# A change to a kernel

A Trainium2 kernel in Tile. Each change is traced through the code before it is run; then its result is given, and at the end why.

## The inputs

From the reference program:

~~~python
kernel_name = 'mk_prb_d1_jaxref_r4_db5d02'
~~~

The reference program's inputs, by name, type and shape:

~~~text
L0_attn_x: float32 [2, 2048, 256]
L0_attn_time_decay: float32 [256]
L0_attn_time_mix_k: float32 [1, 1, 256]
L0_attn_time_mix_v: float32 [1, 1, 256]
L0_attn_time_mix_r: float32 [1, 1, 256]
L0_attn_Wk: float32 [256, 256]
L0_attn_Wv: float32 [256, 256]
L0_attn_Wr: float32 [256, 256]
L0_attn_Wo: float32 [256, 256]
L0_attn_ln_g: float32 [256]
L0_attn_ln_b: float32 [256]
L0_ffn_W1: float32 [8, 256, 1024]
L0_ffn_b1: float32 [8, 1024]
L0_ffn_W2: float32 [8, 1024, 256]
L0_ffn_b2: float32 [8, 256]
L0_ffn_Wr: float32 [256, 8]
L0_ffn_br: float32 [8]
~~~

## The kernel

This version passes the check below.

~~~python
from contextlib import ExitStack
import concourse.bass as bass
import concourse.tile as tile
from concourse import mybir
from concourse.bass import ts
from concourse.masks import make_identity
from concourse._compat import with_exitstack
F32 = mybir.dt.float32
BF16 = mybir.dt.bfloat16
F16 = mybir.dt.float16
I32 = mybir.dt.int32
AF = mybir.ActivationFunctionType
ALU = mybir.AluOpType
AX = mybir.AxisListType
PSUM = bass.MemoryType.PSUM
DRAM = bass.MemoryType.DRAM
SP = mybir.EngineType.SP
LN_EPS = 1e-5
DEN_EPS = 1e-8
FLT_MAX = 3.4028234663852886e38
@with_exitstack
def rwkv_moe_block(
    ctx: ExitStack,
    tc: tile.TileContext,
    x: bass.AP,
    time_decay: bass.AP,
    time_mix_k: bass.AP,
    time_mix_v: bass.AP,
    time_mix_r: bass.AP,
    wkT: bass.AP,
    wvT: bass.AP,
    wrT: bass.AP,
    woT: bass.AP,
    ln_g: bass.AP,
    ln_b: bass.AP,
    w1: bass.AP,
    b1: bass.AP,
    w2: bass.AP,
    b2: bass.AP,
    w_router: bass.AP,
    b_router: bass.AP,
    out: bass.AP,
):
    nc = tc.nc
    P = 128
    B, T, C = x.shape
    E, _, H = w1.shape
    K = 2
    NC = C // P
    NH = H // P
    TB = 512
    NS = TB // P
    NTOK = B * T
    NB = NTOK // TB
    BPS = T // TB
    NT = NTOK // P
    NU = K * NT + E - 1
    NPAIR = K * NT // 2
    NSING = NU - 2 * NPAIR
    NRARE = 2
    NW = NPAIR + NSING
    KMAX = (NU + 1) // 2
    NFULL = -((E * (2 * P - 1) - K * NTOK) // (2 * P))
    ROW = C + 2 * E
    HT = NT // 2
    EW = 32
    x_rows = x.rearrange("b t d -> (b t) d")
    x_t = x.rearrange("b (n p) d -> p (b n) d", p=P)
    out_rows = out.rearrange("b t d -> (b t) d")
    out_t = out.rearrange("b (n p) d -> p (b n) d", p=P)
    const = ctx.enter_context(tc.tile_pool(name="const", bufs=1))
    dram = ctx.enter_context(tc.tile_pool(name="dram", bufs=1, space=DRAM))
    small = ctx.enter_context(tc.tile_pool(name="small", bufs=2))
    kvr_pool = ctx.enter_context(tc.tile_pool(name="kvr", bufs=NB // 2))
    ps_h = ctx.enter_context(tc.tile_pool(name="ps_h", bufs=2, space=PSUM))
    ps_y = ctx.enter_context(tc.tile_pool(name="ps_y", bufs=2, space=PSUM))
    ps_a = ctx.enter_context(tc.tile_pool(name="ps_a", bufs=2, space=PSUM))
    ps_t = ctx.enter_context(tc.tile_pool(name="ps_t", bufs=2, space=PSUM))
    table = dram.tile([NTOK, ROW], F32, name="table")
    acc = dram.tile([NTOK + 2 * P, C], F32, name="acc")
    rare = dram.tile([NTOK + 2 * P, C], F32, name="rare")
    table_t = table.rearrange("(n p) r -> p n r", p=P)
    rare_t = rare[0:NTOK, :].rearrange("(n p) d -> p n d", p=P)
    acc_t = acc[0:NTOK, :].rearrange("(n p) d -> p n d", p=P)
    projecting = ctx.enter_context(ExitStack())
    mixes = projecting.enter_context(tc.tile_pool(name="mixes", bufs=6))
    routing = ctx.enter_context(ExitStack())
    xa_pool = routing.enter_context(tc.tile_pool(name="xa", bufs=1))
    rout = routing.enter_context(tc.tile_pool(name="rout", bufs=1))
    fronts = routing.enter_context(ExitStack())
    rpool = fronts.enter_context(tc.tile_pool(name="rpool", bufs=2, side="right"))
    xts = []
    def load_x(b):
        t = rpool.tile([P, NS, C], F32, tag="x", bufs=NB - 1, name=f"x_{b}")
        if b:
            nc.sync.dma_start(t, x_t[:, ts(b, NS), :])
        else:
            for i in (slice(0, 1), slice(1, 2), slice(2, NS)):
                nc.sync.dma_start(t[:, i, :], x_t[:, i, :])
        xts.append(t)
    load_x(0)
    NV = 6
    n_rows = E * NH + NV * NC
    rows = rpool.tile([n_rows, P], F32, bufs=1, name="rows")
    vectors = (
        time_decay,
        time_mix_k.rearrange("a b c -> (a b c)"),
        time_mix_v.rearrange("a b c -> (a b c)"),
        time_mix_r.rearrange("a b c -> (a b c)"),
        ln_g,
        ln_b,
    )
    nc.scalar.dma_start(rows[0 : E * NH, :], b1.rearrange("e (c p) -> (e c) p", p=P))
    for i, v in enumerate(vectors):
        r0 = E * NH + i * NC
        nc.scalar.dma_start(rows[r0 : r0 + NC, :], v.rearrange("(c p) -> c p", p=P))
    wr_sb = const.tile([P, NC, EW], F32, name="wr_sb")
    nc.gpsimd.memset(wr_sb, 0.0)
    nc.scalar.dma_start(wr_sb[:, :, 0:E], w_router.rearrange("(c p) e -> p c e", p=P))
    br_bc = const.tile([P, E], F32, name="br_bc")
    nc.scalar.dma_start(br_bc, b_router.rearrange("(a e) -> a e", a=1).to_broadcast([P, E]))
    attn_w = []
    for b, (nm, src) in zip((4, 5, 6, NB), (("wk", wkT), ("wv", wvT), ("wr", wrT), ("wo", woT))):
        while len(xts) < b:
            load_x(len(xts))
        t = const.tile([P, NC, C], F32, name=nm)
        nc.sync.dma_start(t, src.rearrange("(c p) o -> p c o", p=P))
        attn_w.append(t)
    wk_sb, wv_sb, wrr_sb, wo_sb = attn_w
    ident = const.tile([P, P], F32, name="ident")
    make_identity(nc, ident)
    power = rout.tile([P, HT], F32, name="power")
    nc.vector.memset(power, -0.5)
    prio = rout.tile([P, NT, E], F32, name="prio")
    for e in range(E):
        nc.vector.memset(prio[:, :, e : e + 1], float(E - e))
    den_eps = const.tile([P, 1], F32, name="den_eps")
    nc.vector.memset(den_eps, DEN_EPS)
    ones = const.tile([P, P], BF16, name="ones")
    nc.vector.memset(ones, 1.0)
    restart = rout.tile([P, E, NT], F32, name="restart")
    nc.vector.memset(restart, 1.0)
    nc.vector.memset(restart[:, :, 0:1], 0.0)
    restart3 = rout.tile([P, 3, E], F32, name="restart3")
    nc.vector.memset(restart3, 1.0)
    nc.vector.memset(restart3[:, :, 0:1], 0.0)
    rr_all = rout.tile([P, NT], F32, name="rr_all")
    ve_all = rout.tile([P, NT], F32, name="ve_all")
    sd2 = const.tile([P, NT], F32, name="sd2")
    sps = [ps_y.tile([P, HT, EW], F32, tag="py", name=f"sp{h}") for h in range(2)]
    rrs, mrrs, xaTs = [None] * NB, [None] * NB, [None] * NB
    mvs = [None] * NB
    def mk(nm, shape):
        return rpool.tile(shape, F32, bufs=1, name=nm)
    def stats(b, i0=0, i1=NS):
        if i0 == 0:
            mvs[b] = (mk(f"st_{b}", [P, NS, 6]), mk(f"mv_{b}", [P, NS, 2]))
        st, mv = mvs[b]
        for i in range(i0, i1):
            nc.vector.bn_stats(st[:, i, :], xts[b][:, i, :])
            nc.vector.bn_aggr(mv[:, i, :], st[:, i, :])
        if i1 < NS:
            return
        mean, var = mv[:, :, 0], mv[:, :, 1]
        at = ts(b, NS)
        w = mk(f"w_{b}", [P, NS])
        nc.gpsimd.tensor_scalar(w, var, 1.0 + LN_EPS, LN_EPS * LN_EPS, ALU.mult, ALU.add)
        rrs[b] = rr_all[:, at]
        nc.gpsimd.tensor_tensor(rrs[b], w, power[:, 0:NS], ALU.pow)
        nc.gpsimd.tensor_scalar(ve_all[:, at], var, LN_EPS, 0.0, ALU.add, ALU.add)
        mrrs[b] = (mean, mk(f"mrr_{b}", [P, NS]))
    def divisors(half):
        at = slice(half * HT, (half + 1) * HT)
        nc.gpsimd.tensor_tensor(rs[:, at], ve_all[:, at], power, ALU.pow)
    def undivided():
        inv_rr = rt("inv_rr", (P, NT))
        nc.vector.reciprocal(inv_rr, rr_all)
        nc.vector.tensor_tensor(sd2, rs, inv_rr, ALU.mult)
    x2s = [None] * NB
    def normed(b):
        xt = xts[b]
        mean, mrr = mrrs[b]
        nc.vector.scalar_tensor_tensor(mrr, mean, -1.0, rrs[b], ALU.mult, ALU.mult)
        x2 = x2s[b] = rpool.tile([P, NS, C], F32, tag="x2", bufs=3, name=f"x2_{b}")
        for t in range(NS):
            r, m = rrs[b][:, t : t + 1], mrr[:, t : t + 1]
            if t:
                nc.vector.tensor_scalar(x2[:, t, :], xt[:, t, :], r, m, ALU.mult, ALU.add)
            else:
                nc.scalar.activation(x2[:, t, :], xt[:, t, :], AF.Identity, bias=m, scale=r)
        nc.sync.dma_start(table_t[:, ts(b, NS), 0:C], x2)
    x2Ts = [None] * NB
    def turned(b):
        x2 = x2s[b]
        x2T = x2Ts[b] = rpool.tile([P, NC, TB], F32, tag="x2T", name=f"x2T_{b}")
        xaT = xaTs[b] = xa_pool.tile([P, NC, TB + 1], F32, name=f"xaT_{b}")
        if b % BPS == 0:
            nc.gpsimd.memset(xaT[:, :, 0:1], 0.0)
        else:
            nc.gpsimd.tensor_copy(xaT[:, :, 0:1], xaTs[b - 1][:, :, TB : TB + 1])
        tps = []
        for c in range(NC):
            tp = ps_t.tile([P, TB], F32, tag="pt", name=f"tp_{b}_{c}")
            for t in range(NS):
                nc.tensor.transpose(tp[:, ts(t, P)], x2[:, t, ts(c, P)], ident)
            tps.append(tp)
            if b:
                nc.scalar.copy(x2T[:, c, :], tp)
            nc.scalar.activation(
                xaT[:, c, 1 : TB + 1], tp, AF.Identity, bias=vec(5, c), scale=vec(4, c)
            )
        if b == 0:
            for c in range(NC):
                nc.scalar.copy(x2T[:, c, :], tps[c])
    s8s = [None] * NB
    def scored(b):
        p8 = ps_a.tile([P, P], F32, tag="pa", name=f"p8_{b}")
        for c in range(NC):
            for t in range(NS):
                nc.tensor.matmul(
                    p8[t * EW : (t + 1) * EW, :], wr_sb[:, c, :], x2Ts[b][:, c, ts(t, P)],
                    start=(c == 0), stop=(c == NC - 1), skip_group_check=True,
                    tile_position=(0, t * EW),
                )
        s8s[b] = rpool.tile([P, P], F32, tag="s8", name=f"s8_{b}")
        nc.scalar.copy(s8s[b], p8)
    def routed(b):
        i = b * NS % HT
        sp = sps[b * NS // HT][:, i : i + NS, :]
        nc.tensor.transpose(sp.rearrange("p t e -> p (t e)"), s8s[b], ident)
    blends = [[] for _ in range(NB)]
    NDX = 3
    ahead = []
    def preparer():
        for b in range(NDX, NB):
            for i in range(3):
                m = mixes.tile([P, NC, TB], F32, tag="mix", name=f"mix{i}_{b}")
                for c in range(NC):
                    nc.scalar.activation(
                        m[:, c, :], xaTs[b][:, c, 0:TB], AF.Copy, scale=unmixed[:, i, c : c + 1]
                    )
                ahead.append(m)
                yield
    preparing = preparer()
    def prepare(n):
        for _ in range(n):
            next(preparing)
    def blender():
        for b in range(NB):
            now, last = xaTs[b][:, :, 1 : TB + 1], xaTs[b][:, :, 0:TB]
            if b < NDX:
                dx = mixes.tile([P, NC, TB], F32, tag="dx", bufs=1, name=f"dx_{b}")
                for c in (slice(0, 1), slice(1, NC)) if b == 0 else (slice(0, NC),):
                    nc.vector.tensor_tensor(dx[:, c, :], now[:, c, :], last[:, c, :], ALU.subtract)
            for i in range(3):
                if b < NDX:
                    m = mixes.tile([P, NC, TB], F32, tag="mix", name=f"mix{i}_{b}")
                    by, other = dx, last
                else:
                    m = ahead.pop(0)
                    by, other = now, m
                for c in range(NC):
                    nc.vector.scalar_tensor_tensor(
                        m[:, c, :], by[:, c, :], vec(1 + i, c), other[:, c, :],
                        ALU.mult, ALU.add,
                    )
                blends[b].append(m)
                yield
    blending = blender()
    def mix(n):
        for _ in range(n):
            next(blending)
    kvr = [None] * NB
    def pieces():
        for b in range(NB):
            pool = kvr_pool if b < NB // 2 else kvr_late
            kvr[b] = pool.tile([P, 3, NC, TB], F32, tag="kvr", name=f"kvr_{b}")
            for i, (w, f, sign) in enumerate(
                ((wk_sb, AF.Exp, 1.0), (wv_sb, AF.Copy, 1.0), (wrr_sb, AF.Exp, -1.0))
            ):
                for o in range(NC):
                    m = blends[b][i]
                    p = ps_a.tile([P, TB], F32, tag="pa", name=f"p{i}_{b}_{o}")
                    for c in range(NC):
                        nc.tensor.matmul(
                            p, w[:, c, ts(o, P)], m[:, c, :], start=(c == 0), stop=(c == NC - 1)
                        )
                    nc.scalar.activation(kvr[b][:, i, o, :], p, f, scale=sign)
                    yield
    projected = pieces()
    def some(n):
        for _ in range(n):
            next(projected)
    def rt(nm, shape=(P, NT, E), dtype=F32, tag=None):
        return rout.tile(list(shape), dtype, tag=tag or nm, name=nm)
    rs = rt("rs", (P, NT))
    score, rest, cand = rt("score"), rt("rest"), rt("cand")
    hot1, hot2 = rt("hot1"), rt("hot2")
    m1, m2, top = rt("m1", (P, NT)), rt("m2", (P, NT)), rt("top", (P, NT))
    hot = rt("hot", (P, E, NT), BF16)
    def bt(ap, n=NT):
        return ap.unsqueeze(2).to_broadcast([P, n, E])
    def be(ap):
        return ap.unsqueeze(2).to_broadcast([P, E, NT])
    def first_best(s, m, h):
        nc.vector.tensor_reduce(m, s, AX.X, ALU.max)
        nc.vector.tensor_tensor(cand, s, bt(m), ALU.is_equal)
        nc.vector.tensor_tensor(cand, cand, prio, ALU.mult)
        nc.vector.tensor_reduce(top, cand, AX.X, ALU.max)
        nc.vector.tensor_tensor(h, cand, bt(top), ALU.is_equal)
    def best_two():
        for half in range(2):
            t = slice(half * HT, (half + 1) * HT)
            nc.vector.tensor_tensor(
                score[:, t, :], sps[half][:, :, 0:E], bt(sd2[:, t], HT), ALU.mult
            )
        nc.vector.tensor_tensor(
            score, score, br_bc.unsqueeze(1).to_broadcast([P, NT, E]), ALU.add
        )
        nc.vector.tensor_scalar_max(score, score, 0.0)
        first_best(score, m1, hot1)
        flat = "p t e -> p (t e)"
        nc.vector.scalar_tensor_tensor(
            rest.rearrange(flat), hot1.rearrange(flat), -FLT_MAX, score.rearrange(flat),
            ALU.mult, ALU.add,
        )
        first_best(rest, m2, hot2)
        nc.vector.tensor_tensor(hot.rearrange("p e t -> p t e"), hot1, hot2, ALU.add)
    order = ctx.enter_context(tc.manual_schedule())
    idle = rpool.tile([P, TB], BF16, bufs=1, name="idle")
    nc.vector.memset(idle, 0.0)
    warm = ps_h.tile([P, TB], F32, tag="ph", name="warm")
    def keep_warm(n):
        for _ in range(n):
            nc.tensor.matmul(warm, idle[:, 0:P], idle, start=True, stop=True)
    keep_warm(13)
    stats(0)
    stats(1, 0, 2)
    normed(0)
    colp = ps_t.tile([P, n_rows], F32, tag="pt", name="colp")
    nc.tensor.transpose(colp, rows, ident[:n_rows, :n_rows])
    cols = const.tile([P, n_rows], F32, name="cols")
    nc.scalar.copy(cols, colp)
    b1cols = dram.tile([E, P, NH], F32, name="b1cols")
    def vec(i, c):
        j = E * NH + i * NC + c
        return cols[:, j : j + 1]
    td = const.tile([P, NC], F32, name="td")
    unmixed = const.tile([P, 3, NC], F32, name="unmixed")
    stats(1, 2, NS)
    keep_warm(4)
    turned(0)
    mix(1)
    upper = const.tile([P, P], BF16, name="upper")
    nc.gpsimd.memset(upper, 1.0)
    nc.gpsimd.affine_select(
        out=upper, in_=upper, compare_op=ALU.is_gt, fill=0.0, base=0,
        pattern=[[1, P]], channel_multiplier=-1,
    )
    def count(nm, n, dtype=F32, base=0, step=1, chan=0, pool=rout):
        t = pool.tile([P, n], dtype, name=nm)
        nc.gpsimd.iota(
            t, [[step, n]], base=base, channel_multiplier=chan,
            allow_small_or_imprecise_dtypes=True,
        )
        return t
    CH = 8
    def ramp(nm, n):
        t = rout.tile([P, n, 2], F16, name=nm)
        nc.gpsimd.iota(
            t, [[1, n], [0, 2]], base=0, channel_multiplier=0,
            allow_small_or_imprecise_dtypes=True,
        )
        return t
    lo_iota, hi_iota = ramp("lo_iota", P), ramp("hi_iota", NU)
    e_iota = count("e_iota", E)
    k_iota = count("k_iota", KMAX)
    u_iota = count("u_iota", NSING, base=2 * NPAIR)
    token = rout.tile([P, NT], F16, name="token")
    for i in range(2):
        nc.gpsimd.iota(
            token[:, i * HT : (i + 1) * HT], [[P, HT]], base=(-NTOK // 2, 1)[i],
            channel_multiplier=1, allow_small_or_imprecise_dtypes=True,
        )
    rest_row = rout.tile([P, NU], F32, name="rest_row")
    nc.gpsimd.iota(
        rest_row[:, 0 : NU - 1].rearrange("p (a b) -> p a b", b=2), [[0, NU // 2], [P, 2]],
        base=NTOK, channel_multiplier=1, allow_small_or_imprecise_dtypes=True,
    )
    nc.gpsimd.iota(
        rest_row[:, NU - 1 : NU], [[0, 1]], base=NTOK, channel_multiplier=1,
        allow_small_or_imprecise_dtypes=True,
    )
    less = rout.tile([P, NU], F32, name="less")
    nc.gpsimd.tensor_scalar(less, rest_row, float(-NTOK // 2), 0.0, ALU.add, ALU.add)
    zero = rpool.tile([P, C], F32, bufs=1, name="zero")
    nc.gpsimd.memset(zero, 0.0)
    normed(1)
    keep_warm(8)
    some(2)
    turned(1)
    nc.scalar.activation(td, cols[:, E * NH : E * NH + NC], AF.Exp)
    mix(2)
    some(2)
    scored(0)
    stats(2)
    stats(3)
    normed(2)
    some(1)
    routed(0)
    scored(1)
    turned(2)
    mix(1)
    some(1)
    routed(1)
    normed(3)
    mix(1)
    some(1)
    turned(3)
    scored(2)
    some(1)
    stats(4)
    mix(1)
    normed(4)
    some(1)
    routed(2)
    turned(4)
    scored(3)
    stats(5)
    stats(6)
    divisors(0)
    normed(5)
    some(1)
    routed(3)
    turned(5)
    some(1)
    scored(4)
    stats(7)
    normed(6)
    some(1)
    routed(4)
    turned(6)
    scored(5)
    normed(7)
    divisors(1)
    mix(1)
    some(1)
    routed(5)
    turned(7)
    scored(6)
    mix(2)
    nc.vector.tensor_scalar(
        unmixed.rearrange("p a c -> p (a c)"),
        cols[:, E * NH + NC : E * NH + 4 * NC], -1.0, 1.0, ALU.mult, ALU.add,
    )
    prepare(2)
    some(1)
    scored(7)
    routed(6)
    mix(1)
    some(1)
    routed(7)
    undivided()
    best_two()
    nc.sync.dma_start(
        b1cols.rearrange("e p h -> p e h"),
        cols[:, 0 : E * NH].rearrange("p (e h) -> p e h", e=E),
    )
    nc.sync.dma_start(acc[0:NTOK, :], x_rows)
    for i in range(2):
        nc.sync.dma_start(acc[NTOK + i * P : NTOK + (i + 1) * P, :], zero)
    fronts.close()
    kvr_late = ctx.enter_context(tc.tile_pool(name="kvr_late", bufs=NB // 2, side="right"))
    some(5)
    pre = ps_t.tile([P, 2, E * NT], F32, tag="pt", name="pre")
    hot_flat = hot.rearrange("p e t -> p (e t)")
    nc.tensor.matmul(pre[:, 0, :], upper, hot_flat, start=True, stop=True)
    nc.tensor.matmul(pre[:, 1, :], ones, hot_flat, start=True, stop=True)
    diff = rt("diff", (P, NT))
    nc.gpsimd.tensor_tensor(diff, m2, m1, ALU.subtract)
    e2 = rt("e2", (P, NT))
    nc.scalar.activation(e2, diff, AF.Exp)
    tot = rt("tot", (P, NT))
    nc.gpsimd.tensor_scalar(tot, e2, 1.0, 0.0, ALU.add, ALU.add)
    prepare(2)
    mix(3)
    some(4)
    cum = rt("cum", (P, E, NT))
    cum_flat = cum.rearrange("p e t -> p (e t)")
    nc.vector.tensor_tensor_scan(
        cum_flat, restart.rearrange("p e t -> p (e t)"), pre[:, 1, :], 0.0, ALU.mult, ALU.add
    )
    ni = rt("ni", (P, 3, E), I32)
    nc.vector.tensor_copy(ni[:, 0, :], cum[:, :, NT - 1])
    rank = rt("rank", (P, E, NT))
    rank_flat = rank.rearrange("p e t -> p (e t)")
    nc.vector.tensor_tensor(rank_flat, cum_flat, pre[:, 1, :], ALU.subtract)
    nc.vector.tensor_scalar(ni[:, 1, :], ni[:, 0, :], 8, None, ALU.logical_shift_right)
    nc.vector.tensor_scalar(ni[:, 2, :], ni[:, 0, :], 2 * P - 1, None, ALU.bitwise_and)
    nc.vector.tensor_tensor(rank_flat, rank_flat, pre[:, 0, :], ALU.add)
    fhs = rt("fhs", (P, 3, E))
    rem = rt("rem", (P, E))
    nc.vector.tensor_copy(fhs[:, 0, :], ni[:, 1, :])
    nc.vector.tensor_copy(rem, ni[:, 2, :])
    g1 = rt("g1", (P, NT))
    nc.vector.reciprocal(g1, tot)
    nc.vector.tensor_scalar(fhs[:, 1, :], rem, float(P + 1), None, ALU.is_ge)
    nc.vector.scalar_tensor_tensor(
        fhs[:, 2, :], rem, 1.0, fhs[:, 1, :], ALU.is_ge, ALU.subtract
    )
    fcum = rt("fcum", (P, 3, E))
    nc.vector.tensor_tensor_scan(
        fcum.rearrange("p a e -> p (a e)"), restart3.rearrange("p a e -> p (a e)"),
        fhs.rearrange("p a e -> p (a e)"), 0.0, ALU.mult, ALU.add,
    )
    fbef = rt("fbef", (P, 3, E))
    nc.vector.tensor_tensor(fbef, fcum, fhs, ALU.subtract)
    full = fcum[:, 0, E - 1 : E]
    base_h = rt("base_h", (P, E))
    nc.vector.tensor_scalar(base_h, fbef[:, 1, :], full, float(2 * P), ALU.add, ALU.mult)
    pairs = rt("pairs", (P, 1))
    nc.vector.tensor_tensor(pairs, full, fcum[:, 1, E - 1 : E], ALU.add)
    pairs_p = rt("pairs_p", (P, 1))
    nc.vector.tensor_scalar(pairs_p, pairs, float(P), None, ALU.mult)
    at_s = rt("at_s", (P, E))
    nc.vector.tensor_scalar(at_s, fbef[:, 2, :], pairs, float(P), ALU.add, ALU.mult)
    base_s = rt("base_s", (P, E))
    nc.vector.tensor_scalar(base_s, at_s, float(NPAIR * P), pairs_p, ALU.min, ALU.max)
    nc.vector.tensor_tensor(base_s, base_s, at_s, ALU.add)
    base_f = rt("base_f", (P, E))
    nc.vector.tensor_scalar(base_f, fbef[:, 0, :], float(2 * P), None, ALU.mult)
    thr = rt("thr", (P, E))
    nc.vector.tensor_scalar(thr, fhs[:, 0, :], float(2 * P), None, ALU.mult)
    nc.vector.tensor_tensor(base_h, base_h, base_s, ALU.subtract)
    nc.vector.tensor_tensor(base_h, base_h, fhs[:, 1, :], ALU.mult)
    nc.vector.tensor_tensor(base_h, base_h, base_s, ALU.add)
    delta = rt("delta", (P, E))
    nc.vector.scalar_tensor_tensor(
        delta, fcum[:, 0, :], float(-2 * P), base_h, ALU.mult, ALU.add
    )
    prepare(2)
    mix(1)
    some(2)
    pos = rt("pos", (P, E, NT))
    nc.vector.tensor_tensor(pos, rank, be(thr), ALU.is_ge)
    nc.vector.tensor_tensor(pos, pos, be(delta), ALU.mult)
    nc.vector.tensor_tensor(pos, pos, rank, ALU.add)
    nc.vector.tensor_tensor(pos, pos, be(base_f), ALU.add)
    mix(1)
    some(2)
    prepare(2)
    g2 = rt("g2", (P, NT))
    nc.gpsimd.tensor_tensor(g2, e2, g1, ALU.mult)
    r1, r2 = rt("r1", tag="cum"), rt("r2", tag="rank")
    nc.gpsimd.tensor_tensor(r1, hot1, bt(g1), ALU.mult)
    nc.gpsimd.tensor_tensor(r2, hot2, bt(g2), ALU.mult)
    rw = rt("rw", (P, NT, 2 * E))
    nc.gpsimd.tensor_tensor(rw[:, :, 0:E], r2, r1, ALU.add)
    nc.gpsimd.tensor_copy(rw[:, :, E : 2 * E], bt(sd2))
    nc.sync.dma_start(table_t[:, :, C:ROW], rw)
    posk = rt("posk", (P, K, NT))
    for k, h in enumerate((hot1, hot2)):
        at = rt(f"at{k}", tag=("score", "rest")[k])
        nc.vector.tensor_tensor(at, pos.rearrange("p e t -> p t e"), h, ALU.mult)
        nc.vector.tensor_reduce(posk[:, k, :], at, AX.X, ALU.add)
    posi = rt("posi", (P, K * NT), I32)
    nc.vector.tensor_copy(posi, posk.rearrange("p k t -> p (k t)"))
    half = rt("half", (P, 2, K * NT), I32)
    nc.vector.tensor_scalar(half[:, 0, :], posi, P - 1, None, ALU.bitwise_and)
    nc.vector.tensor_scalar(half[:, 1, :], posi, 7, None, ALU.logical_shift_right)
    lohi = rt("lohi", (P, 2, K * NT), F16)
    nc.vector.tensor_copy(lohi, half)
    lo, hi = lohi[:, 0, :], lohi[:, 1, :]
    mix(1)
    some(2)
    whose_i = const.tile([P, NW], I32, name="whose_i")
    rarely = const.tile([P, 1], I32, name="rarely")
    mine = const.tile([P, NW, E], F32, name="mine")
    def holds(nm, places, limits):
        n, k = places.shape[1], limits.shape[1]
        c = rt(f"{nm}_c", (P, n, k))
        nc.vector.tensor_tensor(
            c, places.unsqueeze(2).to_broadcast([P, n, k]),
            limits.unsqueeze(1).to_broadcast([P, n, k]), ALU.is_ge,
        )
        r = rt(f"{nm}_r", (P, n))
        nc.vector.tensor_reduce(r, c, AX.X, ALU.add)
        return r
    whose = rt("whose", (P, NW))
    def experts_of_places():
        limits = rt("limits", (P, 3, E))
        nc.vector.tensor_copy(limits[:, 0, :], fcum[:, 0, :])
        nc.vector.tensor_scalar(limits[:, 1, :], fcum[:, 1, :], full, None, ALU.add)
        nc.vector.tensor_scalar(limits[:, 2, :], fcum[:, 2, :], pairs, None, ALU.add)
        by_pair = holds("by_pair", k_iota, limits.rearrange("p a e -> p (a e)"))
        nth = rt("nth", (P, NSING))
        taken = rt("taken", (P, 1))
        nc.vector.tensor_scalar(taken, pairs, float(NPAIR), pairs, ALU.max, ALU.add)
        nc.vector.tensor_scalar(nth, u_iota, taken, None, ALU.subtract)
        by_single = holds("by_single", nth, fcum[:, 2, :])
        for i, n in enumerate((full, pairs)):
            after = rt(f"after{i}", (P, KMAX))
            nc.vector.tensor_scalar(after, k_iota, n, float(-E), ALU.is_ge, ALU.mult)
            nc.vector.tensor_tensor(by_pair, by_pair, after, ALU.add)
        nc.vector.tensor_copy(whose[:, 0:NPAIR], by_pair[:, 0:NPAIR])
        split = rt("split", (P, NSING))
        nc.vector.tensor_scalar(split, nth, 0.0, None, ALU.is_lt)
        n = KMAX - NPAIR
        part = rt("part", (P, 2 * n))
        nc.vector.tensor_copy(
            part.rearrange("p (a b) -> p a b", b=2),
            by_pair[:, NPAIR:KMAX].unsqueeze(2).to_broadcast([P, n, 2]),
        )
        part = part[:, 0:NSING]
        nc.vector.tensor_tensor(part, part, by_single, ALU.subtract)
        nc.vector.tensor_tensor(part, part, split, ALU.mult)
        nc.vector.tensor_tensor(whose[:, NPAIR:NW], part, by_single, ALU.add)
        nc.vector.tensor_scalar_min(whose, whose, float(E - 1))
        nc.vector.tensor_copy(whose_i, whose)
    def experts_later():
        last = rt("last", (P, 2))
        nc.vector.tensor_scalar(last[:, 0:1], fcum[:, 2, E - 1 : E], pairs, None, ALU.add)
        nc.vector.tensor_scalar(
            last[:, 1:2], last[:, 0:1], float(NPAIR), pairs, ALU.min, ALU.max
        )
        nc.vector.tensor_scalar(
            last[:, 0:1], last[:, 0:1], last[:, 1:2], float(NRARE - NU), ALU.add, ALU.add
        )
        nc.vector.tensor_scalar_max(rarely, last[:, 0:1], 0.0)
        nc.vector.tensor_tensor(
            mine, whose.unsqueeze(2).to_broadcast([P, NW, E]),
            e_iota.unsqueeze(1).to_broadcast([P, NW, E]), ALU.is_equal,
        )
    inv = ps_y.tile([P, NU], F32, tag="py", name="inv")
    opool = routing.enter_context(tc.tile_pool(name="opool", bufs=3))
    MIX, SOME = (0, 1, 0, 1, 0, 1, 0, 1), (1, 1, 1, 2, 1, 1, 1, 0)
    for i0 in range(0, K * NT, CH):
        tables = []
        for nm, n, src, ramp2 in (("a", P, lo, lo_iota), ("b", NU, hi, hi_iota)):
            t = opool.tile([P, CH // 2, n, 2], F16, tag=f"oh_{nm}", name=f"oh_{nm}_{i0}")
            nc.vector.tensor_tensor(
                t,
                ramp2.unsqueeze(1).to_broadcast([P, CH // 2, n, 2]),
                src[:, i0 : i0 + CH].rearrange("p (a b) -> p a b", b=2).unsqueeze(2)
                .to_broadcast([P, CH // 2, n, 2]),
                ALU.is_equal,
            )
            tables.append(t)
        a, bq = tables
        bt_ = opool.tile([P, CH // 2, NU, 2], F16, tag="oh_t", name=f"oh_t_{i0}")
        t0 = i0 % NT
        nc.vector.tensor_tensor(
            bt_, bq,
            token[:, t0 : t0 + CH].rearrange("p (a b) -> p a b", b=2).unsqueeze(2)
            .to_broadcast([P, CH // 2, NU, 2]),
            ALU.mult,
        )
        prepare(MIX[i0 // CH])
        mix(MIX[i0 // CH])
        for i in range(CH):
            nc.tensor.matmul(
                inv, a[:, i // 2, :, i % 2], bt_[:, i // 2, :, i % 2],
                start=(i0 + i == 0), stop=(i0 + i == K * NT - 1),
            )
        some(SOME[i0 // CH])
    empty = rt("empty", (P, NU))
    nc.vector.scalar_tensor_tensor(empty, inv, 0.0, less, ALU.is_equal, ALU.mult)
    row = rt("row", (P, NU))
    nc.vector.tensor_scalar(row, inv, 0.0, None, ALU.is_gt)
    nc.vector.tensor_tensor(row, inv, row, ALU.subtract)
    into = const.tile([P, NU], I32, name="into")
    nc.vector.scalar_tensor_tensor(into, row, float(NTOK // 2), empty, ALU.add, ALU.add)
    frm = const.tile([P, NU], I32, name="frm")
    nc.vector.tensor_scalar_min(frm, into, float(NTOK - 1))
    experts_of_places()
    prepare(3)
    mix(4)
    experts_later()
    routing.close()
    gpool = ctx.enter_context(tc.tile_pool(name="gpool", bufs=4, side="right"))
    wpool = ctx.enter_context(tc.tile_pool(name="wpool", bufs=2, side="right"))
    before, carry = {}, {}
    def scans(b, o):
        first = b % BPS == 0
        ek, v = kvr[b][:, 0, o, :], kvr[b][:, 1, o, :]
        decay = td[:, o : o + 1].to_broadcast([P, TB])
        last = [0.0, 0.0] if first else carry[o]
        d = a1.tile([P, TB], F32, tag=f"den{o}", name=f"den_{b}_{o}")
        n = a1.tile([P, TB], F32, tag=f"num{o}", name=f"num_{b}_{o}")
        nc.vector.tensor_tensor_scan(d, decay, ek, last[0], ALU.mult, ALU.add)
        kv = a1.tile([P, TB], F32, tag="kv", name=f"kv_{b}_{o}")
        nc.vector.tensor_tensor(kv, ek, v, ALU.mult)
        nc.vector.tensor_tensor_scan(n, decay, kv, last[1], ALU.mult, ALU.add)
        before[o] = (d, n)
        if (b + 1) % BPS:
            carry[o] = []
            for i, t in enumerate((d, n)):
                c = small.tile([P, 1], F32, tag=f"last{o}{i}", name=f"last{i}_{b}_{o}")
                nc.vector.tensor_copy(c, t[:, TB - 1 : TB])
                carry[o].append(c)
    zs = {}
    def gated(b, o):
        if o == 0:
            zs[b] = a1.tile([P, NC, TB], F32, tag="z", name=f"z_{b}")
        d, n = before[o]
        er = kvr[b][:, 2, o, :]
        dn = a1.tile([P, TB], F32, tag="dn", name=f"dn_{b}_{o}")
        nc.scalar.activation(dn, d, AF.Identity, bias=den_eps)
        nc.vector.scalar_tensor_tensor(dn, er, 1.0, dn, ALU.add, ALU.mult)
        nc.vector.reciprocal(dn, dn)
        nc.vector.tensor_tensor(zs[b][:, o, :], n, dn, ALU.mult)
    def attended(b):
        z = zs[b]
        o_sb = a1.tile([P, NS, C], F32, tag="o_sb", name=f"o_sb_{b}")
        for t in range(NS):
            op = ps_a.tile([P, C], F32, tag="pa", name=f"op_{b}_{t}")
            for c in range(NC):
                nc.tensor.matmul(
                    op, z[:, c, ts(t, P)], wo_sb[:, c, :], start=(c == 0), stop=(c == NC - 1)
                )
            nc.scalar.copy(o_sb[:, t, :], op)
        return o_sb
    seq = []
    for i in range(NPAIR - NFULL):
        seq.append(NPAIR - 1 - i)
        if i < NSING - NRARE:
            seq.append(NPAIR + i)
    SW = len(seq)
    seq += list(range(NFULL - 1, -1, -1))
    NSTEP = len(seq)
    seq += list(range(NW - NRARE, NW))
    assert len(seq) == NW
    def units(w):
        return [2 * w, 2 * w + 1] if w < NPAIR else [NPAIR + w]
    weights, rows_of, xTs, gates = {}, {}, {}, {}
    def expert_of(s):
        w = seq[s]
        return nc.values_load(
            whose_i[0:1, w : w + 1], engines=[SP], min_val=0, max_val=E - 1,
            skip_runtime_bounds_check_because="held to the experts by a minimum above",
        )
    def load_first(s):
        ev = expert_of(s)
        b1_sb = wpool.tile([P, NH], F32, tag="b1", bufs=3, name=f"b1_{s}")
        nc.sync.dma_start(b1_sb, b1cols[bass.ds(ev, 1)].rearrange("a p h -> p (a h)"))
        w1_sb = wpool.tile([P, NC, H], F32, tag="w1", bufs=3, name=f"w1_{s}")
        nc.sync.dma_start(w1_sb, w1[bass.ds(ev, 1)].rearrange("a (c p) h -> p (a c) h", p=P))
        weights[s, 1] = (w1_sb, b1_sb)
    def load_second(s):
        ev = expert_of(s)
        b2_sb = wpool.tile([P, C], F32, tag="b2", name=f"b2_{s}")
        nc.sync.dma_start(b2_sb, b2[bass.ds(ev, 1), :].to_broadcast([P, C]))
        w2_sb = wpool.tile([P, NH, C], F32, tag="w2", name=f"w2_{s}")
        nc.sync.dma_start(w2_sb, w2[bass.ds(ev, 1)].rearrange("a (c p) d -> p (a c) d", p=P))
        weights[s, 2] = (w2_sb, b2_sb)
    def gather(s):
        rows_of[s] = []
        for i, u in enumerate(units(seq[s])):
            g = gpool.tile([P, ROW], F32, tag=f"xg{i}", name=f"xg_{s}_{i}")
            nc.gpsimd.indirect_dma_start(
                out=g, out_offset=None, in_=table,
                in_offset=bass.IndirectOffsetOnAxis(ap=frm[:, u : u + 1], axis=0),
                bounds_check=NTOK - 1,
            )
            rows_of[s].append(g)
    def unnorm(s):
        for g in rows_of[s]:
            nc.vector.tensor_scalar(
                g[:, 0:C], g[:, 0:C], g[:, C + E : C + E + 1], None, ALU.mult
            )
    def gate(s):
        gates[s] = []
        for i, g in enumerate(rows_of[s]):
            gm = small.tile([P, E], F32, tag=f"gm{i}", name=f"gm_{s}_{i}")
            nc.vector.tensor_tensor(gm, g[:, C : C + E], mine[:, seq[s], :], ALU.mult)
            g1_ = small.tile([P, 1], F32, tag=f"gate{i}", bufs=3, name=f"gate_{s}_{i}")
            nc.vector.tensor_reduce(g1_, gm, AX.X, ALU.add)
            gates[s].append(g1_)
    def turn(s):
        n = len(rows_of[s]) * P
        xp = ps_t.tile([P, NC, n], F32, tag="pt", name=f"xp_{s}")
        for i, g in enumerate(rows_of[s]):
            for c in range(NC):
                nc.tensor.transpose(xp[:, c, ts(i, P)], g[:, ts(c, P)], ident)
        xT = xTs[s] = gpool.tile([P, NC, n], F32, tag="xT", bufs=2, name=f"xT_{s}")
        nc.vector.tensor_copy(xT, xp)
    def first_product(s):
        w1_sb, b1_sb = weights[s, 1]
        xT = xTs[s]
        n = xT.shape[2]
        hs = []
        for j in range(NH):
            hp = ps_h.tile([P, n], F32, tag="ph", name=f"hp_{s}_{j}")
            for c in range(NC):
                nc.tensor.matmul(
                    hp, w1_sb[:, c, ts(j, P)], xT[:, c, :], start=(c == 0), stop=(c == NC - 1)
                )
            h = hpool.tile([P, 2 * P], F32, tag="h", name=f"h_{s}_{j}")
            nc.scalar.activation(h[:, 0:n], hp, AF.Relu, bias=b1_sb[:, j : j + 1])
            hs.append(h)
        return hs
    def second_product(s, hs, i):
        w2_sb, b2_sb = weights[s, 2]
        u = units(seq[s])[i]
        yp = ps_y.tile([P, C], F32, tag="py", name=f"yp_{s}_{i}")
        for j in range(NH):
            nc.tensor.matmul(
                yp, hs[j][:, ts(i, P)], w2_sb[:, j, :], start=(j == 0), stop=(j == NH - 1)
            )
        y = ypool.tile([P, C], F32, tag="y", name=f"y_{s}_{i}")
        if s == NSTEP - 1:
            nc.vector.scalar_tensor_tensor(y, yp, gates[s][i], b2g[i], ALU.mult, ALU.add)
        else:
            nc.vector.tensor_tensor(y, yp, b2_sb, ALU.add)
            nc.vector.tensor_scalar(y, y, gates[s][i], None, ALU.mult)
        to, last = (out_rows, NTOK - 1)
        if not SW <= s < NSTEP:
            to, last = (acc if s < SW else rare), NTOK + 2 * P - 1
        return nc.gpsimd.indirect_dma_start(
            out=to, out_offset=bass.IndirectOffsetOnAxis(ap=into[:, u : u + 1], axis=0),
            in_=y, in_offset=None, bounds_check=last, compute_op=ALU.add,
        )
    gather(0)
    gather(1)
    gather(2)
    load_first(0)
    load_second(0)
    load_first(1)
    some(8)
    unnorm(0)
    turn(0)
    some(2)
    gate(0)
    unnorm(1)
    gate(1)
    projecting.close()
    a1 = ctx.enter_context(tc.tile_pool(name="a1", bufs=1))
    hpool = ctx.enter_context(tc.tile_pool(name="hpool", bufs=2 * NH))
    ypool = ctx.enter_context(tc.tile_pool(name="ypool", bufs=5))
    turns = 0
    b2g = []
    for s in range(NSTEP):
        if s != SW:
            if s + 1 < NSTEP:
                load_second(s + 1)
            if s + 2 < NSTEP:
                load_first(s + 2)
        if s + 3 < NSTEP:
            gather(s + 3)
        hs = first_product(s)
        b = NB
        if len(units(seq[s])) == 2:
            b, o = divmod(turns, NC)
            turns += 1
            if o == 0 and 1 <= b <= NB:
                o_sb = attended(b - 1)
                to = (acc_t if s < SW else out_t)[:, ts(b - 1, NS), :]
                nc.gpsimd.dma_start(to, o_sb, accum_op=ALU.add)
        if b < NB:
            scans(b, o)
        if s + 1 < NSTEP:
            turn(s + 1)
        if b < NB:
            gated(b, o)
        if s == NSTEP - 1:
            for i in range(len(units(seq[s]))):
                t = a1.tile([P, C], F32, tag=f"b2g{i}", name=f"b2g_{i}")
                nc.vector.tensor_scalar(t, weights[s, 2][1], gates[s][i], None, ALU.mult)
                b2g.append(t)
        adds = [second_product(s, hs, i) for i in range(len(units(seq[s])))]
        if len(adds) == 2:
            tc.declare_no_dep(
                adds[1].ins, adds[0].ins.name,
                reason="a pair's two units hold different tokens",
            )
        if s + 2 < NSTEP:
            unnorm(s + 2)
            gate(s + 2)
        if s == SW - 1:
            load_second(s + 2)
            load_first(s + 3)
            nc.sync.dma_start(out_rows, acc[0:NTOK, :])
    taken = nc.values_load(
        rarely[0:1, 0:1], min_val=0, max_val=NRARE,
        skip_runtime_bounds_check_because="counted above",
    )
    with tc.If(taken > 0):
        nil = a1.tile([P, NS, C], F32, tag="o_sb", name="nil")
        nc.vector.memset(nil, 0.0)
        for b in range(NB):
            nc.sync.dma_start(rare_t[:, ts(b, NS), :], nil)
        nc.sync.dma_start(rare[NTOK : NTOK + P, :], nil[:, 0, :])
        nc.sync.dma_start(rare[NTOK + P : NTOK + 2 * P, :], nil[:, 0, :])
        for s in range(NSTEP, NW):
            load_first(s)
            load_second(s)
            gather(s)
            unnorm(s)
            gate(s)
            turn(s)
            second_product(s, first_product(s), 0)
        for b in range(NB):
            more = a1.tile([P, NS, C], F32, tag="o_sb", name=f"more_{b}")
            nc.sync.dma_start(more, rare_t[:, ts(b, NS), :])
            nc.gpsimd.dma_start(out_t[:, ts(b, NS), :], more, accum_op=ALU.add)
_P = "L0_attn_"
_F = "L0_ffn_"
_INS = [
    _P + "x", _P + "time_decay", _P + "time_mix_k", _P + "time_mix_v", _P + "time_mix_r",
    _P + "Wk", _P + "Wv", _P + "Wr", _P + "Wo", _P + "ln_g", _P + "ln_b",
    _F + "W1", _F + "b1", _F + "W2", _F + "b2", _F + "Wr", _F + "br",
]
_TRANSPOSED = {_P + "Wk", _P + "Wv", _P + "Wr", _P + "Wo"}
def kernel(**inputs):
    import numpy as _np
    import concourse.bacc as _bacc
    import concourse.tile as _tile
    from concourse import mybir as _mybir
    from concourse.bass_utils import run_bass_kernel_spmd as _run
    nc = _bacc.Bacc("TRN2", target_bir_lowering=False, num_devices=1)
    arrays, args = {}, []
    for name in _INS:
        a = _np.asarray(inputs[name])
        a = _np.ascontiguousarray(a.T if name in _TRANSPOSED else a)
        arrays[f"in_{name}_dram"] = a
        args.append(
            nc.dram_tensor(
                f"in_{name}_dram", a.shape, _mybir.dt.from_np(a.dtype), kind="ExternalInput"
            ).ap()
        )
    shape = _np.asarray(inputs[_P + "x"]).shape
    o = nc.dram_tensor("out_0_dram", shape, _mybir.dt.float32, kind="ExternalOutput").ap()
    with _tile.TileContext(nc) as tc:
        rwkv_moe_block(tc, *args, o)
    r = _run(nc, [arrays], core_ids=[0])
    return r.results[0]["out_0_dram"]
~~~

## The check

Each version is built for the chip and then run in the instruction-level simulator with its race detector on. The run must end, and the outputs must be finite and agree with the reference within bounds. A version can fail by a data race, a semaphore race, a deadlock, NaN or inf, wrong values, a read of memory that it has not written, or a refusal by the build. The simulator fills memory that was never written with NaN and refuses most reads of bytes that still belong to an earlier tile. Tile gives a tile its slot at its first write; tiles of one tag take their slots in the order in which the code first writes them, while other ready work may be reordered; a deadlock over slots is found when the kernel is built. The race detector takes semaphore waits and drains, with what follows from them, as order. Queue order serves between TensorE's matmuls and transposes, except in the row-tile case below; on another engine it does not order a compute instruction's write after an earlier compute instruction's read, whatever the distance. It also counts as data races, when nothing orders them, two engines on one PSUM bank and 32-partition quadrant, reads included; two matmuls from different row tiles of one tiling mode into one bank and quadrant; and two Pool instructions in which different Q7 cores both read or both write the same 16 partitions, the cores being counted from each operand's start partition. A wait on an engine's compute instruction covers its earlier compute instructions. Most reads of SBUF or PSUM bytes last written under another tensor's name are refused, padding included.

## Change 1, to the kernel above

~~~diff
--- before.py
+++ after.py
@@ -239,12 +239,10 @@
                     nc.scalar.activation(
                         m[:, c, :], xaTs[b][:, c, 0:TB], AF.Copy, scale=unmixed[:, i, c : c + 1]
                     )
-                ahead.append(m)
-                yield
+                    if c == NC - 1:
+                        ahead.append(m)
+                    yield
     preparing = preparer()
-    def prepare(n):
-        for _ in range(n):
-            next(preparing)
     def blender():
         for b in range(NB):
             now, last = xaTs[b][:, :, 1 : TB + 1], xaTs[b][:, :, 0:TB]
@@ -271,7 +269,9 @@
         for _ in range(n):
             next(blending)
     kvr = [None] * NB
+    NFIRST = 12
     def pieces():
+        done = 0
         for b in range(NB):
             pool = kvr_pool if b < NB // 2 else kvr_late
             kvr[b] = pool.tile([P, 3, NC, TB], F32, tag="kvr", name=f"kvr_{b}")
@@ -286,6 +286,9 @@
                             p, w[:, c, ts(o, P)], m[:, c, :], start=(c == 0), stop=(c == NC - 1)
                         )
                     nc.scalar.activation(kvr[b][:, i, o, :], p, f, scale=sign)
+                    done += 1
+                    if done > NFIRST:
+                        next(preparing, None)
                     yield
     projected = pieces()
     def some(n):
@@ -453,7 +456,6 @@
         unmixed.rearrange("p a c -> p (a c)"),
         cols[:, E * NH + NC : E * NH + 4 * NC], -1.0, 1.0, ALU.mult, ALU.add,
     )
-    prepare(2)
     some(1)
     scored(7)
     routed(6)
@@ -482,7 +484,6 @@
     nc.scalar.activation(e2, diff, AF.Exp)
     tot = rt("tot", (P, NT))
     nc.gpsimd.tensor_scalar(tot, e2, 1.0, 0.0, ALU.add, ALU.add)
-    prepare(2)
     mix(3)
     some(4)
     cum = rt("cum", (P, E, NT))
@@ -538,7 +539,6 @@
     nc.vector.scalar_tensor_tensor(
         delta, fcum[:, 0, :], float(-2 * P), base_h, ALU.mult, ALU.add
     )
-    prepare(2)
     mix(1)
     some(2)
     pos = rt("pos", (P, E, NT))
@@ -548,7 +548,6 @@
     nc.vector.tensor_tensor(pos, pos, be(base_f), ALU.add)
     mix(1)
     some(2)
-    prepare(2)
     g2 = rt("g2", (P, NT))
     nc.gpsimd.tensor_tensor(g2, e2, g1, ALU.mult)
     r1, r2 = rt("r1", tag="cum"), rt("r2", tag="rank")
@@ -655,7 +654,6 @@
             .to_broadcast([P, CH // 2, NU, 2]),
             ALU.mult,
         )
-        prepare(MIX[i0 // CH])
         mix(MIX[i0 // CH])
         for i in range(CH):
             nc.tensor.matmul(
@@ -673,8 +671,11 @@
     frm = const.tile([P, NU], I32, name="frm")
     nc.vector.tensor_scalar_min(frm, into, float(NTOK - 1))
     experts_of_places()
-    prepare(3)
-    mix(4)
+    mix(2)
+    some(2)
+    mix(1)
+    some(2)
+    mix(1)
     experts_later()
     routing.close()
     gpool = ctx.enter_context(tc.tile_pool(name="gpool", bufs=4, side="right"))
@@ -826,7 +827,7 @@
     load_first(0)
     load_second(0)
     load_first(1)
-    some(8)
+    some(4)
     unnorm(0)
     turn(0)
     some(2)
~~~

### Trace

1. The diff, hunk by hunk.
 - `preparer`: `ahead.append(m)` moves under `if c == NC - 1` and the `yield` moves into the `c` loop. One `next` now issues one activation of a "mix" tile (pool `mixes`, bufs=6).
 - `prepare` is deleted.
 - `pieces`: gains `NFIRST = 12` and a counter `done`, and calls `next(preparing, None)` after each piece once `done > NFIRST`.
 - The calls `prepare(2)` (four of them), `prepare(MIX[...])` and `prepare(3)` are removed.
 - After `experts_of_places()`, `mix(4)` becomes `mix(2) some(2) mix(1) some(2) mix(1)`.
 - The later `some(8)` becomes `some(4)`.
 - No new tensor, PSUM tag or shape appears.

2. Sizes. `stats(7)` and `normed(7)` give NB=8, so NT=32 and K*NT=64. The 8 entries of `MIX` match 64/CH. `xp` of [P, NC, 256] fp32 fits one bank with NC=2. There are 48 pieces, two per blend, so piece p needs blend ceil(p/2). The preparer now has 5*3*2 = 30 steps, in place of 15.

3. Do the generators stay supplied at the end? The calls before the one-hot loop sum to 30 pieces and 16 blends. The loop adds 8 pieces and 4 blends, giving 38 and 20. The new tail reaches 22 blends, 40 pieces, 23, 42, 24. `some(4)` and `some(2)` then give 48. Each piece finds its blend: pieces 39 and 40 need blend 20, 41 and 42 need 21, and 46 needs 23. No generator runs out; the preparer is spent at piece 42, and the default `None` covers later calls. This closes.

4. Does `ahead.pop(0)` ever find an empty list? The first step comes with piece 13, so prepared tile Ak is complete at piece 12+2k. Blend 9+k pops Ak.
 - Blend 10 follows piece 14: A1 is there.
 - Blends 11 to 13 follow piece 20: A2 to A4 are there.
 - Blend 14 follows piece 24, and A5 was complete at 22.
 - Blend 17 follows 31 pieces, and A8 was complete at 28.
 - Blend 22 follows 38: A13 is complete exactly then. Blend 23 follows 40 (A14), and blend 24 follows 42 (A15).
 
 The tail's interleaving supplies each one just in time, so this closes.

5. Can the six "mix" slots deadlock under the manual order? First writes run blends B1 to B7, A1, B8, B9, A2, A3 and so on.
 - A1 is tile 8 and needs tile 2, whose readers are pieces 3 and 4.
 - B8 (tile 9) needs B3, pieces 5 and 6. B9 (tile 10) needs B4, pieces 7 and 8.
 - A2 (tile 11), at piece 15, needs B5, pieces 9 and 10. A4 (tile 13), at piece 19, needs B7, pieces 13 and 14.
 - A5 (tile 14), at piece 21, needs B8, read by pieces 15 and 16.
 - A15 (tile 24), at piece 41, needs A9, pieces 35 and 36.
 
 Every releasing reader is issued earlier, so no cycle exists here.

6. Lifetimes across the pool closes. The last prepared step comes at piece 42, before `routing.close()`, so `xaTs` is still open. The pool `mixes` stays open until `projecting.close()`, which follows piece 48. `kvr_late` opens after `fronts.close()`, and piece 25, the first to use it, comes in the `some(2)` after `delta`. This closes.

7. What does the activation read, and has it been written? The line is `m[:, c, :], xaTs[b][:, c, 0:TB], AF.Copy, scale=unmixed[:, i, c : c + 1]`. `unmixed` has one writer, the `nc.vector.tensor_scalar(unmixed.rearrange(...), ...)` that stands after `scored(6)` and `mix(2)`. In the old code the first `prepare(2)` stood just after that writer. The place of piece 13 now decides. The `some` calls, with running totals:
 - `some(2)` after `keep_warm(8)`: 2. `some(2)` after `mix(2)`: 4.
 - after `normed(2)`: 5. After `turned(2)` and `mix(1)`: 6.
 - after `normed(3)` and `mix(1)`: 7. After `scored(2)`: 8.
 - after `normed(4)`: 9. After `normed(5)`: 10. After `turned(5)`: 11.
 - after `normed(6)`: 12.
 - after `normed(7)`, `divisors(1)`, `mix(1)`: 13.

 `routed(5)`, `turned(7)`, `scored(6)`, `mix(2)` and the writer of `unmixed` come after that call. The next `some(1)`, number 14, is the first one past the writer.

8. Does the counter fire at 13 or 14? `done += 1` runs after the piece's activation and before its `yield`. The first `next(projected)` leaves done=1, so the thirteenth makes done=13, and `13 > NFIRST` holds. `next(preparing, None)` runs inside call 13. It opens the generator at b=3, i=0, c=0 and issues the activation with `scale=unmixed[:, 0, 0:1]`. `xaTs[3]` is ready by then, written in `turned(3)`.

9. Could anything still put the write first? Tile derives dependencies from accesses in the order traced. The read is traced before the write, so no read-after-write edge can lead from the `tensor_scalar` to this ScalarE instruction; at most the later write waits for the read. `manual_schedule` is open as well, entered before `keep_warm(13)`. `unmixed` is a `const` tile with no memset, and `td` beside it is another tile. So a `[128,1]` column of `unmixed` is read before any write to it on every schedule. The Trainium skill's ScalarE page says a scale may be a per-partition pointer operand applied to each element, so these bytes are really fetched. The tile has not even had its first write, which is what gives it a slot.

10. Remaining operands are of the old kinds: ScalarE reading SBUF and writing SBUF, with a [P,1] scale. No PSUM use is new.

11. Weighing. Supply, slots and pool lifetimes all hold. The certain fault is the one-step-early threshold: the first prepared activation consumes `unmixed[:, 0, 0:1]` ahead of its only writer. That is a read of never-written memory, met before any wrong number or NaN could reach an output. A refusal at build because the tile has no slot yet is the lesser alternative. The forecast is a failure by reading unwritten memory.

Verdict before the run: it reads memory that it has not written, or goes out of bounds (chance of passing: 3 in 100).

### Result

The version read memory that it had not written, or went out of bounds.

~~~text
RuntimeError: Attempt to read data for sbuf tensor unmixed_225 (id: 51) accessed memory that's uninitialized
~~~

## Trying a fix

Steps 7 to 9 found this fault: `unmixed_225` in the message is the tile `unmixed`, read by piece 13's preparation before its only writer. Raising `NFIRST` would finish A1 at piece 15, too late for blend 10 after piece 14; moving the writer before `some(1)` keeps every preparation's place.

~~~diff
--- before.py
+++ after.py
@@ -448,4 +448,8 @@
     divisors(1)
     mix(1)
+    nc.vector.tensor_scalar(
+        unmixed.rearrange("p a c -> p (a c)"),
+        cols[:, E * NH + NC : E * NH + 4 * NC], -1.0, 1.0, ALU.mult, ALU.add,
+    )
     some(1)
     routed(5)
@@ -453,8 +457,4 @@
     scored(6)
     mix(2)
-    nc.vector.tensor_scalar(
-        unmixed.rearrange("p a c -> p (a c)"),
-        cols[:, E * NH + NC : E * NH + 4 * NC], -1.0, 1.0, ALU.mult, ALU.add,
-    )
     some(1)
     scored(7)
~~~

The writer of `unmixed` is now traced before piece 13, so each prepared activation depends on it. It reads only `cols`, copied long before, and adds no memory. The threshold stays, so A1 is complete at piece 14 and A13 at piece 38, each just before its blend. The remaining risk is a fault that the first read hid; the recount of six "mix" slots finds each release issued earlier, so a pass is likely. Chance of passing: 90 in 100.

The patched version passed the check.

The run confirms that the moved writer cures the fault and that no other fault hid behind it; the patched version was not run on a chip. No part of the change is given up, and no order is added beyond the read's need for its data. The writer could also stand directly behind the allocation of `unmixed`, where `cols` is already copied; that place was not run.

## Why change 1 failed

The check names this fault: a read of memory that the version has not written. Dependencies follow the order traced, so a writer traced later cannot hold an earlier read back. In the passing kernel the first `prepare(2)` came directly after the writer, and that order in the text was the protection.

A chip would be harmed too: by the Trainium skill's ScalarE page the pointer scale multiplies each element, so the first half (c=0) of that mix tile would be scaled by stale bytes, and blend 10 would use it (not run).

The trace in hindsight. The forecast was right. Steps 7 and 8 decided it, and they hold. Step 11 left open a refusal at build for a missing slot; the message shows that the program was built and the read itself was refused. The patched version keeps the same generators and the same threshold, so its pass bears out the supply, slot and lifetime findings of steps 3 to 6 under the check.

To carry over. When explicit calls to a generator are replaced by a counter inside another generator, find the exact call at which the threshold first fires, increment before or after the test included, and check that every operand of the first step, and of each later one, has its writer traced before the call that issues the step.
